# Gated cross-attention residual, then FP8-quantised gated feed-forward, over eight rows

A Trainium2 kernel in raw Bass, and a series of changes to it. Each change is traced through the code, then its result is given.

The kernel keeps all feed-forward weights in SBUF and processes eight batch rows. Between the tensor engine's matmuls for row b, in its eleven gate and up pairs and its `down` groups, the engines prepare row b + 1: layer norm, scores, softmax, attention, second norm and the quantised `qT`. ScalarE computes the staged norms, exponentials and silu; VectorE computes statistics, the rounding to FP8 values and both residuals; GpSimd zeroes padding, loads weights and takes the inverse roots; the sync queue loads and stores. `ps_gate`, `ps_up`, `ps_down` and `ps_misc` are two banks each, used alternately. Named semaphores, most with counts that grow with the row number, order the hand-overs between engines.

## The inputs

The reference program's inputs, by name, type and shape:

~~~text
x: float32 [8, 256, 1024]
ctx_4096: float32 [8, 256, 1024]
g_xattn: float32 [1]
g_ffn: float32 [1]
L0_ffn_gate_w: float32 [2752, 1024]
L0_ffn_up_w: float32 [2752, 1024]
L0_ffn_down_w: float32 [1024, 2752]
L0_ffn_gate_w_scale: float32 []
L0_ffn_up_w_scale: float32 []
L0_ffn_down_w_scale: float32 []
L0_ffn_gate_in_scale: float32 []
L0_ffn_up_in_scale: float32 []
L0_ffn_down_in_scale: float32 []
~~~

## The kernel

This version passes the check below.

~~~python
from contextlib import ExitStack
import concourse.bass as bass
from concourse import mybir
P = 128
BATCH, SEQ, DIM, INNER = 8, 256, 1024, 2752
TT = SEQ // P
KD = DIM // P
HALVES = DIM // 512
PAIRS = -(-INNER // 256)
KI = 2 * PAIRS
TAIL = INNER - (PAIRS - 1) * 256
DTAIL = INNER - (KI - 1) * P
FULL = PAIRS - 1
EPS = 1e-5
FP8_MAX = 448.0
MIN_NORMAL = 2.0 ** -6
ROUND = 2.0 ** 20
SCORE_SCALE = float(SEQ) ** -0.5
WARM = (56, 20, 150)
def gated_xattn_ffn(nc, x, ctx, ctx_t, scalars, gate_main, gate_tail, up_main, up_tail,
                    down_main, down_tail, out):
    f32, bf16, u16 = mybir.dt.float32, mybir.dt.bfloat16, mybir.dt.uint16
    ALU, ACT, AX = mybir.AluOpType, mybir.ActivationFunctionType, mybir.AxisListType
    es = ExitStack()
    with es:
        def sb(name, shape, dt):
            return es.enter_context(nc.sbuf_tensor(name, shape, dt))
        def ps(name):
            return es.enter_context(nc.psum_tensor(name, [P, 512], f32))
        def sem(name):
            return es.enter_context(nc.semaphore(name))
        w_gate = sb("w_gate", [P, PAIRS, KD, 256], bf16)
        w_up = sb("w_up", [P, PAIRS, KD, 256], bf16)
        w_down = sb("w_down", [P, KI, DIM], bf16)
        hq = sb("hq", [P, KI, SEQ], bf16)
        qT = sb("qT", [P, 2, KD, SEQ], bf16)
        xs = [sb(f"x_row{i}", [P, TT, DIM], f32) for i in range(2)]
        ctx_sb = sb("ctx_sb", [P, TT, DIM], f32)
        ctxT = sb("ctxT", [P, KD, SEQ], f32)
        lnT = sb("lnT", [P, KD, SEQ], f32)
        z = lnT[:, :, :].rearrange("p (s a) n -> p s (a n)", s=2)
        qrow = sb("qrow", [P, 2, DIM], bf16)
        stage = qrow[:, :, :].rearrange("p a n -> p (a n)").bitcast(f32).rearrange("p (s n) -> p s n", s=2)
        probs = stage[:, 1, :].rearrange("p (t c) -> p t c", t=TT)
        zmag = sb("zmag", [P, 2, DIM], bf16)
        act_sb = sb("act_sb", [P, 2, 512], f32)
        hmag = sb("hmag", [P, 2, 512], bf16)
        ident = sb("ident", [P, P], f32)
        ident_b = sb("ident_b", [P, P], bf16)
        sc = sb("sc", [P, 8], f32)
        fac = sb("fac", [P, 8], f32)
        stats = sb("stats", [P, TT, HALVES, 6], f32)
        mv = sb("mv", [P, TT, 2], f32)
        veps = sb("veps", [P, TT], f32)
        rstd = sb("rstd", [P, TT], f32)
        nhalf = sb("nhalf", [P, TT], f32)
        nm = sb("nm", [P, TT], f32)
        rs2 = sb("rs2", [P, TT, 2], f32)
        nm2 = sb("nm2", [P, TT, 2], f32)
        rs2r = sb("rs2r", [P, TT, 2], f32)
        nm2r = sb("nm2r", [P, TT, 2], f32)
        mx = sb("mx", [P, TT], f32)
        nmx = sb("nmx", [P, TT], f32)
        den = sb("den", [P, TT], f32)
        rden = sb("rden", [P, TT], f32)
        ps_gate = [ps("ps_gate0"), ps("ps_gate1")]
        ps_up = [ps("ps_up0"), ps("ps_up1")]
        ps_down = [ps("ps_down0"), ps("ps_down1")]
        ps_misc = [ps("ps_misc0"), ps("ps_misc1")]
        s_scal = sem("scalars_loaded")
        s_x = [[sem(f"x_loaded{i}_{t}") for t in range(TT)] for i in range(2)]
        s_ctx = sem("ctx_loaded")
        s_ctxt = sem("ctxT_loaded")
        s_wgu = [sem(f"gate_up_weights{p}") for p in range(PAIRS)]
        s_wd = [sem(f"down_weights{h}") for h in range(2)]
        s_store = [sem(f"out_stored{t}") for t in range(TT)]
        s_pad = sem("padding_zeroed")
        s_ident = sem("identity_zeroed")
        s_const = sem("constants_ready")
        s_tanh = sem("tanh_ready")
        s_fac = sem("factors_ready")
        s_var = sem("variance_ready")
        s_rstd = sem("rstd_ready")
        s_nm1 = sem("norm1_ready")
        s_staged = sem("ln_staged")
        s_lnx = sem("ln_transposed")
        s_lne = sem("lnT_written")
        s_score = sem("scores_done")
        s_max = sem("max_ready")
        s_exp = sem("exp_done")
        s_prob = sem("probs_ready")
        s_att = sem("attended")
        s_x1 = sem("x1_ready")
        s_nm2 = sem("norm2_ready")
        s_zmag = sem("scaled_z_ready")
        s_z = sem("z_ready")
        s_q = sem("q_ready")
        s_qx = sem("q_transposed")
        s_qe = sem("qT_written")
        s_gate = sem("gate_done")
        s_up = sem("up_done")
        s_silu = sem("silu_done")
        s_h = sem("hidden_made")
        s_hq = sem("hidden_quantised")
        s_down = sem("down_done")
        s_out = sem("out_ready")
        s_dve = sem("dve_chain")
        NG = TT * HALVES
        NJ = 2 * TT
        def first(b):
            return isinstance(b, int) and b == 0
        block = es.enter_context(nc.Block())
        @block.sync
        def _(sp):
            sp.dma_start(sc[:, :], scalars.to_broadcast([P, 8])).then_inc(s_scal, 16)
            def load_x(a, t, odd):
                sp.dma_start(xs[odd][:, t, :], x[bass.ds(a, 1), t * P:(t + 1) * P, :].rearrange("o p n -> p (o n)"))\
                    .then_inc(s_x[odd][t], 16)
            def load_ctxt(a):
                sp.dma_start(ctxT[:, :, :], ctx_t[bass.ds(a, 1), :, :, :].rearrange("o p k n -> p (o k) n"))\
                    .then_inc(s_ctxt, 16)
            def load_ctx(a):
                sp.dma_start(ctx_sb[:, :, :], ctx[bass.ds(a, 1), :, :].rearrange("o (t p) n -> p (o t) n", p=P))\
                    .then_inc(s_ctx, 16)
            def store(b, t, odd):
                sp.wait_ge(s_out, NG * b + HALVES * (t + 1))
                sp.dma_start(out[bass.ds(b, 1), t * P:(t + 1) * P, :].rearrange("o p n -> p (o n)"), xs[odd][:, t, :])\
                    .then_inc(s_store[t], 16)
            def row(b, odd, following):
                if following:
                    sp.wait_ge(s_score, TT * b + 2 * TT)
                    load_ctxt(b + 2)
                    sp.wait_ge(s_att, NG * b + 2 * NG)
                    load_ctx(b + 2)
                for t in range(TT):
                    store(b, t, odd)
                    if following:
                        sp.wait_ge(s_store[t], 16 * b + 16)
                        load_x(b + 2, t, odd)
            for t in range(TT):
                load_x(0, t, 0)
            load_ctxt(0)
            load_ctx(0)
            for t in range(TT):
                load_x(1, t, 1)
            sp.wait_ge(s_score, TT)
            load_ctxt(1)
            sp.wait_ge(s_att, NG)
            load_ctx(1)
            with sp.Fori(0, BATCH - 3, 2) as b:
                row(b, 0, True)
                row(b + 1, 1, True)
            row(BATCH - 2, 0, False)
            row(BATCH - 1, 1, False)
            for t in range(TT):
                sp.wait_ge(s_store[t], 16 * BATCH)
        @block.gpsimd
        def _(pool):
            pool.memset(w_gate[:, FULL, :, TAIL:256], 0.0).then_inc(s_pad, 1)
            pool.memset(w_up[:, FULL, :, TAIL:256], 0.0).then_inc(s_pad, 1)
            pool.wait_ge(s_pad, 2)
            pool.memset(w_down[DTAIL:P, KI - 1, :], 0.0).then_inc(s_pad, 1)
            pool.wait_ge(s_pad, 3)
            pool.memset(nhalf[:, :], -0.5).then_inc(s_const, 1)
            pool.memset(ident[:, :], 0.0).then_inc(s_ident, 1)
            pool.memset(ident_b[:, :], 0.0).then_inc(s_ident, 1)
            pool.wait_ge(s_const, 1)
            pool.wait_ge(s_ident, 2)
            for m in (ident, ident_b):
                pool.affine_select(out=m[:, :], in_=m[:, :], compare_op=ALU.not_equal, fill=1.0,
                                   base=0, pattern=[[-1, P]], channel_multiplier=1).then_inc(s_const, 1)
            def inverse_root(n, t):
                pool.wait_ge(s_var, n + 1)
                pool.tensor_tensor(rstd[:, t:t + 1], veps[:, t:t + 1], nhalf[:, t:t + 1], ALU.pow)\
                    .then_inc(s_rstd, 1)
            def load_pair(p):
                pool.dma_start(w_gate[:, p, :, :], gate_main[:, p, :, :]).then_inc(s_wgu[p], 16)
                pool.dma_start(w_up[:, p, :, :], up_main[:, p, :, :]).then_inc(s_wgu[p], 16)
            load_pair(0)
            load_pair(1)
            for t in range(TT):
                inverse_root(t, t)
            for p in range(2, FULL):
                load_pair(p)
            pool.dma_start(w_gate[:, FULL, :, 0:TAIL], gate_tail).then_inc(s_wgu[FULL], 16)
            pool.dma_start(w_up[:, FULL, :, 0:TAIL], up_tail).then_inc(s_wgu[FULL], 16)
            for t in range(TT):
                inverse_root(TT + t, t)
            half = KI // 2
            pool.dma_start(w_down[:, 0:half, :], down_main[:, 0:half, :]).then_inc(s_wd[0], 16)
            pool.dma_start(w_down[:, half:KI - 1, :], down_main[:, half:KI - 1, :]).then_inc(s_wd[1], 16)
            pool.dma_start(w_down[0:DTAIL, KI - 1, :], down_tail).then_inc(s_wd[1], 16)
            with pool.Fori(1, BATCH) as a:
                for n in range(2 * TT):
                    inverse_root(2 * TT * a + n, n % TT)
        @block.scalar
        def _(act):
            act.wait_ge(s_scal, 16)
            act.activation(fac[:, 0:2], sc[:, 0:2], ACT.Tanh).then_inc(s_tanh, 1)
            def ln_stage(a, i, odd):
                t, h = divmod(i, HALVES)
                if h == 0:
                    act.wait_ge(s_nm1, TT * a + t + 1)
                if i >= 2:
                    act.wait_ge(s_lnx, NG * a + i - 1)
                act.activation(stage[:, i % 2, :], xs[odd][:, t, h * 512:(h + 1) * 512], ACT.Identity,
                               bias=nm[:, t:t + 1], scale=rstd[:, t:t + 1]).then_inc(s_staged, 1)
            def ln_evac(a, i):
                t, h = divmod(i, HALVES)
                act.wait_ge(s_lnx, NG * a + i + 1)
                act.activation(lnT[:, 4 * h:4 * h + 4, t * P:(t + 1) * P],
                               ps_misc[i % 2][:, :].rearrange("p (k n) -> p k n", n=P), ACT.Copy)\
                    .then_inc(s_lne, 1)
            def exps(a):
                for t in range(TT):
                    act.wait_ge(s_max, TT * a + t + 1)
                    act.activation(probs[:, t, :], ps_misc[t][:, 0:SEQ], ACT.Exp, bias=nmx[:, t:t + 1],
                                   scale=SCORE_SCALE, accum_out=den[:, t:t + 1]).then_inc(s_exp, 1)
            def make_z(a, j, odd):
                w, t = divmod(j, TT)
                if w == 0:
                    act.wait_ge(s_nm2, TT * a + t + 1)
                if j >= 2:
                    act.wait_ge(s_q, NJ * a + j - 1)
                act.activation(zmag[:, j % 2, :], xs[odd][:, t, :], ACT.Identity,
                               bias=nm2r[:, t, w:w + 1], scale=rs2r[:, t, w:w + 1]).then_inc(s_zmag, 1)
                act.activation(z[:, j % 2, :], xs[odd][:, t, :], ACT.Identity,
                               bias=nm2[:, t, w:w + 1], scale=rs2[:, t, w:w + 1]).then_inc(s_z, 1)
            def q_evac(a, j):
                w, t = divmod(j, TT)
                act.wait_ge(s_qx, NJ * a + j + 1)
                act.activation(qT[:, w, :, t * P:(t + 1) * P],
                               ps_misc[(j + 1) % 2][:, :].bitcast(bf16).rearrange("p (k n) -> p k n", n=P), ACT.Copy)\
                    .then_inc(s_qe, 1)
            def silu(b, p):
                act.wait_ge(s_gate, PAIRS * b + p + 1)
                if p >= 2 or not first(b):
                    act.wait_ge(s_hq, PAIRS * b + p - 1)
                act.activation(act_sb[:, p % 2, :], ps_gate[p % 2][:, :], ACT.Silu,
                               scale=fac[:, 2:3]).then_inc(s_silu, 1)
            for i in range(NG):
                ln_stage(0, i, 0)
            exps(0)
            make_z(0, 0, 0)
            make_z(0, 1, 0)
            make_z(0, 2, 0)
            q_evac(0, 0)
            make_z(0, 3, 0)
            q_evac(0, 1)
            act.wait_ge(s_fac, 1)
            def row(b, odd, following):
                a = b + 1
                for p in range(PAIRS):
                    if following:
                        if p == 1:
                            ln_stage(a, 0, 1 - odd)
                            ln_stage(a, 1, 1 - odd)
                        if p == 2:
                            ln_evac(a, 0)
                            ln_evac(a, 1)
                        if p == 3:
                            ln_stage(a, 2, 1 - odd)
                            ln_stage(a, 3, 1 - odd)
                        if p == 4:
                            ln_evac(a, 2)
                            ln_evac(a, 3)
                        if p == 5:
                            exps(a)
                        if p == 8:
                            make_z(a, 0, 1 - odd)
                        if p == 9:
                            make_z(a, 1, 1 - odd)
                    silu(b, p)
                    if p == 0 and first(b):
                        q_evac(b, 2)
                        q_evac(b, 3)
                if following:
                    make_z(a, 2, 1 - odd)
                    make_z(a, 3, 1 - odd)
                    q_evac(a, 0)
                    q_evac(a, 1)
                    q_evac(a, 2)
                    q_evac(a, 3)
            row(0, 0, True)
            with act.Fori(1, BATCH - 2, 2) as b:
                row(b, 1, True)
                row(b + 1, 0, True)
            row(BATCH - 1, 1, False)
        @block.tensor
        def _(pe):
            pe.wait_ge(s_const, 3)
            def ln_transposes(a, i):
                pe.wait_ge(s_staged, NG * a + i + 1)
                if i >= 2:
                    pe.wait_ge(s_lne, NG * a + i - 1)
                elif not first(a):
                    pe.wait_ge(s_qe, NJ * a)
                for k in range(4):
                    m = pe.transpose(ps_misc[i % 2][:, k * P:(k + 1) * P], stage[:, i % 2, k * P:(k + 1) * P],
                                     ident[:, :])
                m.then_inc(s_lnx, 1)
            def scores(a):
                pe.wait_ge(s_lne, NG * a + NG)
                pe.wait_ge(s_ctxt, 16 * a + 16)
                for t in range(TT):
                    for k in range(KD):
                        m = pe.matmul(ps_misc[t][:, 0:SEQ], lnT[:, k, t * P:(t + 1) * P],
                                      ctxT[:, k, :], start=(k == 0), stop=(k == KD - 1))
                    m.then_inc(s_score, 1)
            def keep_warm(n):
                for _ in range(n):
                    pe.matmul(ps_down[0][:, 0:P], ident_b[:, :], ident_b[:, :], start=True, stop=True)
            def attend(a, g):
                c, h = divmod(g, HALVES)
                if g == 0:
                    pe.wait_ge(s_prob, a + 1)
                    pe.wait_ge(s_ctx, 16 * a + 16)
                if g >= 2:
                    pe.wait_ge(s_x1, NG * a + g - 1)
                for t in range(TT):
                    m = pe.matmul(ps_misc[(g + 1) % 2][:, :], probs[:, t, c * P:(c + 1) * P],
                                  ctx_sb[:, t, h * 512:(h + 1) * 512], start=(t == 0), stop=(t == TT - 1))
                m.then_inc(s_att, 1)
            def q_transposes(a, j):
                pe.wait_ge(s_q, NJ * a + j + 1)
                if j >= 2:
                    pe.wait_ge(s_qe, NJ * a + j - 1)
                else:
                    pe.wait_ge(s_x1, NG * a + NG - 1 + j)
                for k in range(KD):
                    m = pe.transpose(ps_misc[(j + 1) % 2][:, :].bitcast(bf16)[:, k * P:(k + 1) * P],
                                     qrow[:, j % 2, k * P:(k + 1) * P], ident_b[:, :])
                m.then_inc(s_qx, 1)
            def product(b, p, w):
                if p == 0:
                    pe.wait_ge(s_qe, NJ * b + TT * (w + 1))
                if w == 0:
                    pe.wait_ge(s_wgu[p], 32)
                    if p >= 2 or not first(b):
                        pe.wait_ge(s_h, PAIRS * b + p - 1)
                wt, bank, done = ((w_gate, ps_gate, s_gate), (w_up, ps_up, s_up))[w]
                for i in range(2):
                    for k in range(KD):
                        m = pe.matmul(bank[p % 2][:, i * SEQ:(i + 1) * SEQ], wt[:, p, k, i * P:(i + 1) * P],
                                      qT[:, w, k, :], start=(k == 0), stop=(k == KD - 1))
                m.then_inc(done, 1)
            def down(b, g, k0, k1):
                t, h = divmod(g, HALVES)
                if k0 == 0 and (g >= 2 or not first(b)):
                    pe.wait_ge(s_out, NG * b + g - 1)
                for k in range(k0, k1):
                    if g == 0 and k % 2 == 0:
                        pe.wait_ge(s_hq, PAIRS * b + k // 2 + 1)
                    if g == 0 and k == 0:
                        pe.wait_ge(s_wd[0], 16)
                    if g == 0 and k == KI // 2:
                        pe.wait_ge(s_wd[1], 32)
                    m = pe.matmul(ps_down[g % 2][:, :], hq[:, k, t * P:(t + 1) * P],
                                  w_down[:, k, h * 512:(h + 1) * 512], start=(k == 0), stop=(k == KI - 1))
                if k1 == KI:
                    m.then_inc(s_down, 1)
            keep_warm(WARM[0])
            for i in range(NG):
                ln_transposes(0, i)
            scores(0)
            keep_warm(WARM[1])
            for g in range(NG):
                attend(0, g)
            keep_warm(WARM[2])
            q_transposes(0, 0)
            q_transposes(0, 1)
            pe.wait_ge(s_pad, 3)
            def row(b, following):
                a = b + 1
                for p in range(PAIRS):
                    product(b, p, 0)
                    if p == 0 and first(b):
                        q_transposes(b, 2)
                        q_transposes(b, 3)
                    if following:
                        if p == 1:
                            ln_transposes(a, 0)
                            ln_transposes(a, 1)
                        if p == 4:
                            scores(a)
                        if p == 6:
                            attend(a, 2)
                            attend(a, 3)
                    product(b, p, 1)
                    if following:
                        if p == 3:
                            ln_transposes(a, 2)
                            ln_transposes(a, 3)
                        if p == 5:
                            attend(a, 0)
                            attend(a, 1)
                down(b, 0, 0, KI - 2)
                down(b, 1, 0, KI // 2)
                down(b, 0, KI - 2, KI)
                down(b, 1, KI // 2, KI)
                if following:
                    q_transposes(a, 0)
                    q_transposes(a, 1)
                down(b, 2, 0, KI)
                if following:
                    q_transposes(a, 2)
                down(b, 3, 0, KI)
                if following:
                    q_transposes(a, 3)
            row(0, True)
            with pe.Fori(1, BATCH - 1) as b:
                row(b, True)
            row(BATCH - 1, False)
        @block.vector
        def _(dve):
            marks = [0]
            def mark(ins):
                marks[0] += 1
                ins.then_inc(s_dve, 1)
                return marks[0]
            def need(n):
                dve.wait_ge(s_dve, n)
            def fence():
                need(marks[0])
                dve.sem_clear(s_dve)
                marks[0] = 0
            dve.wait_ge(s_scal, 16)
            need(mark(dve.reciprocal(fac[:, 5:8], sc[:, 5:8])))
            dve.scalar_tensor_tensor(out=fac[:, 2:3], in0=sc[:, 2:3], scalar=-1.0, in1=sc[:, 5:6],
                                     op0=ALU.mult, op1=ALU.mult)
            need(mark(dve.scalar_tensor_tensor(out=fac[:, 3:4], in0=sc[:, 3:4], scalar=sc[:, 6:7], in1=fac[:, 7:8],
                                               op0=ALU.mult, op1=ALU.mult)))
            need(mark(dve.tensor_scalar(fac[:, 3:4], fac[:, 3:4], -1.0, None, ALU.mult)))
            dve.wait_ge(s_tanh, 1)
            dve.scalar_tensor_tensor(out=fac[:, 4:5], in0=sc[:, 4:5], scalar=sc[:, 7:8], in1=fac[:, 1:2],
                                     op0=ALU.mult, op1=ALU.mult).then_inc(s_fac, 1)
            dve.wait_ge(s_fac, 1)
            def tile_stats(t, h, odd):
                return mark(dve.bn_stats(stats[:, t, h, :], xs[odd][:, t, h * 512:(h + 1) * 512]))
            def aggregate(t):
                return mark(dve.bn_aggr(mv[:, t, :], stats[:, t, :, :].rearrange("p h s -> p (h s)")))
            def variance(t):
                dve.tensor_scalar(veps[:, t:t + 1], mv[:, t:t + 1, 1], EPS, None, ALU.add).then_inc(s_var, 1)
            def ln1_stats(a, t, odd):
                dve.wait_ge(s_x[odd][t], 8 * a + 16 - 8 * odd)
                for h in range(HALVES):
                    n = tile_stats(t, h, odd)
                need(n)
                need(aggregate(t))
                variance(t)
            def norm1(a, t):
                dve.wait_ge(s_rstd, 2 * TT * a + t + 1)
                dve.scalar_tensor_tensor(out=nm[:, t:t + 1], in0=mv[:, t:t + 1, 0], scalar=-1.0,
                                         in1=rstd[:, t:t + 1], op0=ALU.mult, op1=ALU.mult).then_inc(s_nm1, 1)
            def norm2(a, t):
                dve.wait_ge(s_rstd, 2 * TT * a + TT + t + 1)
                n = mark(dve.tensor_scalar(rs2[:, t, :], fac[:, 5:7], rstd[:, t:t + 1], None, ALU.mult))
                need(n)
                n = mark(dve.tensor_scalar(nm2[:, t, :], rs2[:, t, :], mv[:, t:t + 1, 0], -1.0, ALU.mult, ALU.mult))
                dve.tensor_scalar(rs2r[:, t, :], rs2[:, t, :], ROUND, None, ALU.mult)
                need(n)
                dve.tensor_scalar(nm2r[:, t, :], nm2[:, t, :], ROUND, None, ALU.mult).then_inc(s_nm2, 1)
            def maxima(a, t):
                dve.wait_ge(s_score, TT * a + t + 1)
                need(mark(dve.reduce_max(mx[:, t:t + 1], ps_misc[t][:, 0:SEQ], AX.X)))
                dve.tensor_scalar(nmx[:, t:t + 1], mx[:, t:t + 1], -SCORE_SCALE, None, ALU.mult).then_inc(s_max, 1)
            def normalise(a, t):
                dve.wait_ge(s_exp, TT * a + t + 1)
                need(mark(dve.reciprocal(rden[:, t:t + 1], den[:, t:t + 1])))
                last = dve.tensor_scalar(probs[:, t, :], probs[:, t, :], rden[:, t:t + 1], None, ALU.mult)
                if t == TT - 1:
                    last.then_inc(s_prob, 1)
            def residual1(a, g, odd):
                c, h = divmod(g, HALVES)
                dve.wait_ge(s_att, NG * a + g + 1)
                at = xs[odd][:, c, h * 512:(h + 1) * 512]
                return dve.scalar_tensor_tensor(out=at, in0=ps_misc[(g + 1) % 2][:, :], scalar=fac[:, 0:1], in1=at,
                                                op0=ALU.mult, op1=ALU.add).then_inc(s_x1, 1)
            def attended(a, t, odd):
                for h in range(HALVES):
                    residual1(a, t * HALVES + h, odd)
                dve.wait_ge(s_x1, NG * a + HALVES * (t + 1))
                for h in range(HALVES):
                    n = tile_stats(t, h, odd)
                need(n)
                need(aggregate(t))
                variance(t)
            at = {}
            def hidden_product(b, p):
                dve.wait_ge(s_silu, PAIRS * b + p + 1)
                dve.wait_ge(s_up, PAIRS * b + p + 1)
                v = act_sb[:, p % 2, :]
                dve.scalar_tensor_tensor(out=v, in0=ps_up[p % 2][:, :], scalar=fac[:, 3:4], in1=v,
                                         op0=ALU.mult, op1=ALU.mult).then_inc(s_h, 1)
            def hidden_exponent(b, p):
                dve.wait_ge(s_h, PAIRS * b + p + 1)
                high = act_sb[:, p % 2, :].bitcast(u16).rearrange("p (n two) -> p n two", two=2)[:, :, 1]
                at["exponent"] = mark(dve.tensor_scalar(hmag[:, p % 2, :].bitcast(u16), high, 0x7F80, 0x0040,
                                                        ALU.bitwise_and, ALU.bitwise_or))
            def hidden_range(p):
                need(at["exponent"])
                m = hmag[:, p % 2, :]
                at["magnitude"] = mark(dve.tensor_scalar(m, m, 1.5 * MIN_NORMAL, 1.5 * 2.0 ** 8, ALU.max, ALU.min))
            def hidden_add(p):
                need(at["magnitude"])
                v = act_sb[:, p % 2, :]
                at["sum"] = mark(dve.scalar_tensor_tensor(out=v, in0=hmag[:, p % 2, :], scalar=ROUND, in1=v,
                                                          op0=ALU.mult, op1=ALU.add))
            def hq_pair(p):
                return hq[:, 2 * p:2 * p + 2, :].rearrange("p a n -> p (a n)")
            def hidden_subtract(b, p):
                if p == 0 and not first(b):
                    dve.wait_ge(s_down, NG * b)
                need(at["sum"])
                at["rounded"] = mark(dve.scalar_tensor_tensor(out=hq_pair(p), in0=hmag[:, p % 2, :], scalar=-ROUND,
                                                              in1=act_sb[:, p % 2, :], op0=ALU.mult, op1=ALU.add))
            def hidden_clip(p):
                need(at["rounded"])
                dve.tensor_scalar(hq_pair(p), hq_pair(p), FP8_MAX, -FP8_MAX, ALU.min, ALU.max).then_inc(s_hq, 1)
            row_at = {}
            def row_exponent(a, j):
                dve.wait_ge(s_zmag, NJ * a + j + 1)
                m = zmag[:, j % 2, :].bitcast(u16)
                row_at["exponent", j] = mark(dve.tensor_scalar(m, m, 0x7F80, 0x0040, ALU.bitwise_and, ALU.bitwise_or))
            def row_add(a, j):
                dve.wait_ge(s_z, NJ * a + j + 1)
                need(row_at["exponent", j])
                v = z[:, j % 2, :]
                row_at["sum", j] = mark(dve.scalar_tensor_tensor(
                    out=v, in0=zmag[:, j % 2, :], scalar=1.5 * MIN_NORMAL * ROUND, in1=v, op0=ALU.max, op1=ALU.add))
            def row_subtract(a, j):
                if j >= 2:
                    dve.wait_ge(s_qx, NJ * a + j - 1)
                need(row_at["sum", j])
                row_at["rounded", j] = mark(dve.scalar_tensor_tensor(
                    out=qrow[:, j % 2, :], in0=zmag[:, j % 2, :], scalar=1.5 * MIN_NORMAL * ROUND, in1=z[:, j % 2, :],
                    op0=ALU.max, op1=ALU.subtract))
            def row_clip(j):
                need(row_at["rounded", j])
                dve.tensor_scalar(qrow[:, j % 2, :], qrow[:, j % 2, :], FP8_MAX, -FP8_MAX, ALU.min, ALU.max)\
                    .then_inc(s_q, 1)
            def residual2(b, g, odd):
                t, h = divmod(g, HALVES)
                dve.wait_ge(s_down, NG * b + g + 1)
                at = xs[odd][:, t, h * 512:(h + 1) * 512]
                dve.scalar_tensor_tensor(out=at, in0=ps_down[g % 2][:, :], scalar=fac[:, 4:5], in1=at,
                                         op0=ALU.mult, op1=ALU.add).then_inc(s_out, 1)
            for t in range(TT):
                ln1_stats(0, t, 0)
            for t in range(TT):
                norm1(0, t)
            for i in range(NG):
                t, h = divmod(i, HALVES)
                dve.wait_ge(s_lnx, i + 1)
                dve.tensor_copy(lnT[:, 4 * h:4 * h + 4, t * P:(t + 1) * P],
                                ps_misc[i % 2][:, :].rearrange("p (k n) -> p k n", n=P)).then_inc(s_lne, 1)
            for t in range(TT):
                maxima(0, t)
            for t in range(TT):
                normalise(0, t)
            attended(0, 0, 0)
            norm2(0, 0)
            attended(0, 1, 0)
            norm2(0, 1)
            row_exponent(0, 0)
            row_add(0, 0)
            row_exponent(0, 1)
            row_subtract(0, 0)
            row_add(0, 1)
            row_clip(0)
            row_subtract(0, 1)
            row_exponent(0, 2)
            row_clip(1)
            row_add(0, 2)
            row_exponent(0, 3)
            row_subtract(0, 2)
            row_add(0, 3)
            row_clip(2)
            row_subtract(0, 3)
            row_clip(3)
            def row(b, odd, following):
                fence()
                a = b + 1
                for p in range(PAIRS):
                    if following:
                        if p == 0:
                            ln1_stats(a, 0, 1 - odd)
                            norm1(a, 0)
                        if p == 4:
                            for t in range(TT):
                                maxima(a, t)
                        if p == 6:
                            for t in range(TT):
                                attended(a, t, 1 - odd)
                    hidden_product(b, p)
                    if following and p == 2:
                        norm1(a, 1)
                    if p >= 1:
                        hidden_subtract(b, p - 1)
                    hidden_exponent(b, p)
                    if p >= 1:
                        hidden_clip(p - 1)
                    hidden_range(p)
                    if following:
                        if p == 1:
                            ln1_stats(a, 1, 1 - odd)
                        if p == 6:
                            for t in range(TT):
                                norm2(a, t)
                        if p == 4:
                            for t in range(TT):
                                normalise(a, t)
                        if p == 8:
                            row_exponent(a, 0)
                        if p == 9:
                            row_add(a, 0)
                        if p == 10:
                            row_exponent(a, 1)
                    hidden_add(p)
                    if following and p == 9:
                        row_subtract(a, 0)
                if following:
                    row_clip(0)
                hidden_subtract(b, PAIRS - 1)
                hidden_clip(PAIRS - 1)
                if following:
                    row_add(a, 1)
                    row_subtract(a, 1)
                    row_exponent(a, 2)
                    row_clip(1)
                residual2(b, 0, odd)
                if following:
                    row_add(a, 2)
                    row_exponent(a, 3)
                    row_subtract(a, 2)
                residual2(b, 1, odd)
                if following:
                    row_add(a, 3)
                    row_clip(2)
                    row_subtract(a, 3)
                    row_clip(3)
                residual2(b, 2, odd)
                residual2(b, 3, odd)
            row(0, 0, True)
            with dve.Fori(1, BATCH - 2, 2) as b:
                row(b, 1, True)
                row(b + 1, 0, True)
            row(BATCH - 1, 1, False)
def kernel(x, ctx_4096, g_xattn, g_ffn, L0_ffn_gate_w, L0_ffn_up_w, L0_ffn_down_w, L0_ffn_gate_w_scale,
           L0_ffn_up_w_scale, L0_ffn_down_w_scale, L0_ffn_gate_in_scale, L0_ffn_up_in_scale, L0_ffn_down_in_scale):
    import numpy as np
    import concourse.bacc as bacc
    from concourse.bass_utils import run_bass_kernel_spmd
    def up_pairs(w):
        w = np.asarray(w)
        main = w[:FULL * 256].reshape(FULL, 256, KD, P).transpose(3, 0, 2, 1)
        tail = w[FULL * 256:].reshape(TAIL, KD, P).transpose(2, 1, 0)
        return np.ascontiguousarray(main), np.ascontiguousarray(tail)
    gate_main, gate_tail = up_pairs(L0_ffn_gate_w)
    up_main, up_tail = up_pairs(L0_ffn_up_w)
    down = np.asarray(L0_ffn_down_w)
    down_main = np.ascontiguousarray(down[:, :(KI - 1) * P].reshape(DIM, KI - 1, P).transpose(2, 1, 0))
    down_tail = np.ascontiguousarray(down[:, (KI - 1) * P:].transpose(1, 0))
    ctx = np.ascontiguousarray(np.asarray(ctx_4096))
    ctx_t = np.ascontiguousarray(ctx.reshape(BATCH, SEQ, KD, P).transpose(0, 3, 2, 1))
    scalars = np.concatenate([np.asarray(s).reshape(1, 1) for s in (
        g_xattn, g_ffn, L0_ffn_gate_w_scale, L0_ffn_up_w_scale, L0_ffn_down_w_scale,
        L0_ffn_gate_in_scale, L0_ffn_up_in_scale, L0_ffn_down_in_scale)], axis=1)
    nc = bacc.Bacc("TRN2", target_bir_lowering=False, num_devices=1)
    arrays, args = {}, []
    for name, a in (("x", np.ascontiguousarray(np.asarray(x))), ("ctx", ctx), ("ctx_t", ctx_t), ("scalars", scalars),
                    ("gate_main", gate_main), ("gate_tail", gate_tail), ("up_main", up_main),
                    ("up_tail", up_tail), ("down_main", down_main), ("down_tail", down_tail)):
        arrays[name] = a
        args.append(nc.dram_tensor(name, a.shape, mybir.dt.from_np(a.dtype), kind="ExternalInput").ap())
    args.append(nc.dram_tensor("out", (BATCH, SEQ, DIM), mybir.dt.float32, kind="ExternalOutput").ap())
    gated_xattn_ffn(nc, *args)
    r = run_bass_kernel_spmd(nc, [arrays], core_ids=[0])
    return r.results[0]["out"]
~~~

## The check

Each version is built for the chip and then run in the instruction-level simulator with its race detector on. The run must end, and the outputs must be finite and agree with the reference within bounds. A version can fail by a data race (a PSUM bank conflict among them), a semaphore race, a deadlock, NaN or inf, wrong values, a read of memory that it has not written, or a refusal by the build. The simulator fills memory that was never written with NaN and refuses most reads of bytes that still belong to an earlier tile.

## Change 1, to the kernel above

~~~diff
--- before.py
+++ after.py
@@ -156,11 +156,8 @@
                 sp.wait_ge(s_store[t], 16 * BATCH)
         @block.gpsimd
         def _(pool):
-            pool.memset(w_gate[:, FULL, :, TAIL:256], 0.0).then_inc(s_pad, 1)
-            pool.memset(w_up[:, FULL, :, TAIL:256], 0.0).then_inc(s_pad, 1)
-            pool.wait_ge(s_pad, 2)
             pool.memset(w_down[DTAIL:P, KI - 1, :], 0.0).then_inc(s_pad, 1)
-            pool.wait_ge(s_pad, 3)
+            pool.wait_ge(s_pad, 1)
             pool.memset(nhalf[:, :], -0.5).then_inc(s_const, 1)
             pool.memset(ident[:, :], 0.0).then_inc(s_ident, 1)
             pool.memset(ident_b[:, :], 0.0).then_inc(s_ident, 1)
@@ -245,8 +242,8 @@
             make_z(0, 1, 0)
             make_z(0, 2, 0)
             q_evac(0, 0)
+            q_evac(0, 1)
             make_z(0, 3, 0)
-            q_evac(0, 1)
             act.wait_ge(s_fac, 1)
             def row(b, odd, following):
                 a = b + 1
@@ -339,10 +336,16 @@
                     if p >= 2 or not first(b):
                         pe.wait_ge(s_h, PAIRS * b + p - 1)
                 wt, bank, done = ((w_gate, ps_gate, s_gate), (w_up, ps_up, s_up))[w]
-                for i in range(2):
+                for i in range(2 if p < FULL else 1):
                     for k in range(KD):
                         m = pe.matmul(bank[p % 2][:, i * SEQ:(i + 1) * SEQ], wt[:, p, k, i * P:(i + 1) * P],
                                       qT[:, w, k, :], start=(k == 0), stop=(k == KD - 1))
+                if p == FULL and w == 0:
+                    for k in range(KD):
+                        m = pe.matmul(ps_gate[p % 2][0:DTAIL, SEQ:2 * SEQ], w_gate[:, p, k, P:TAIL], qT[:, 0, k, :],
+                                      start=(k == 0), stop=(k == KD - 1))
+                        pe.matmul(ps_up[p % 2][DTAIL:2 * DTAIL, SEQ:2 * SEQ], w_up[:, p, k, P:TAIL], qT[:, 1, k, :],
+                                  start=(k == 0), stop=(k == KD - 1))
                 m.then_inc(done, 1)
             def down(b, g, k0, k1):
                 t, h = divmod(g, HALVES)
@@ -369,12 +372,14 @@
             keep_warm(WARM[2])
             q_transposes(0, 0)
             q_transposes(0, 1)
-            pe.wait_ge(s_pad, 3)
+            pe.wait_ge(s_pad, 1)
             def row(b, following):
                 a = b + 1
                 for p in range(PAIRS):
-                    product(b, p, 0)
+                    if p != 1 or not first(b):
+                        product(b, p, 0)
                     if p == 0 and first(b):
+                        product(b, 1, 0)
                         q_transposes(b, 2)
                         q_transposes(b, 3)
                     if following:
@@ -489,9 +494,18 @@
             def hidden_product(b, p):
                 dve.wait_ge(s_silu, PAIRS * b + p + 1)
                 dve.wait_ge(s_up, PAIRS * b + p + 1)
-                v = act_sb[:, p % 2, :]
-                dve.scalar_tensor_tensor(out=v, in0=ps_up[p % 2][:, :], scalar=fac[:, 3:4], in1=v,
-                                         op0=ALU.mult, op1=ALU.mult).then_inc(s_h, 1)
+                if p < FULL:
+                    v = act_sb[:, p % 2, :]
+                    dve.scalar_tensor_tensor(out=v, in0=ps_up[p % 2][:, :], scalar=fac[:, 3:4], in1=v,
+                                             op0=ALU.mult, op1=ALU.mult).then_inc(s_h, 1)
+                else:
+                    v = act_sb[:, p % 2, 0:SEQ]
+                    dve.scalar_tensor_tensor(out=v, in0=ps_up[p % 2][:, 0:SEQ], scalar=fac[:, 3:4], in1=v,
+                                             op0=ALU.mult, op1=ALU.mult)
+                    v = act_sb[0:DTAIL, p % 2, SEQ:2 * SEQ]
+                    dve.scalar_tensor_tensor(out=v, in0=ps_up[p % 2][DTAIL:2 * DTAIL, SEQ:2 * SEQ],
+                                             scalar=fac[0:DTAIL, 3:4], in1=v, op0=ALU.mult, op1=ALU.mult)\
+                        .then_inc(s_h, 1)
             def hidden_exponent(b, p):
                 dve.wait_ge(s_h, PAIRS * b + p + 1)
                 high = act_sb[:, p % 2, :].bitcast(u16).rearrange("p (n two) -> p n two", two=2)[:, :, 1]
~~~

The change drops the zero padding of w_gate and w_up, computes the last pair's half-width tail by narrow matmuls into ps_gate and ps_up, and reorders some first-row work. Two things are to be checked: whether every ps_gate element that silu reads in the last pair is written and its unused rows cannot affect down, and whether the ps_up tail matmuls are ordered against hidden_product's reads.

In the last pair p is 10, so the banks are `ps_gate[0]` and `ps_up[0]`. The `i` loop writes columns 0:256 of `ps_gate[0]` on 128 rows, and the narrow matmuls write columns 256:512 on rows 0:64, using weight columns `P:TAIL`, so no line reads the weight columns that are no longer zeroed. Rows 64:128 there keep pair 8's finite products, so silu reads only written elements. Those rows end, clipped to ±448, in rows 64:128 of `hq[:, 21, :]`. `w_down[DTAIL:P, KI - 1, :]` is zero there and `pe.wait_ge(s_pad, 1)` covers its memset, so they add nothing.

The up tail is written inside `product(b, 10, 0)`, after its wait for `s_h` at 11*b + 9, when `hidden_product` of pair 8 has read the bank. `s_up` is raised by the later `product(b, 10, 1)`. The Trainium skill's page "PSUM — Partial Sum Buffer" states that matmuls complete in program order and that a starting matmul clears bits, not data. `hidden_product` waits for `s_up` at 11*b + 11, so it reads the finished tail.

In row 0, `product(0, 1, 0)` fills the unused `ps_gate[1]`, and `q_evac(0, 1)` needs `q_transposes(0, 1)` and so `row_clip(1)`, which VectorE issues before its first use of `make_z(0, 3, 0)`.

Verdict: it passes the check.

Result: the version passed the check.

## Change 2, on top of change 1

~~~diff
--- before.py
+++ after.py
@@ -209,10 +209,11 @@
                                ps_misc[i % 2][:, :].rearrange("p (k n) -> p k n", n=P), ACT.Copy)\
                     .then_inc(s_lne, 1)
             def exps(a):
+                act.wait_ge(s_max, a + 1)
                 for t in range(TT):
-                    act.wait_ge(s_max, TT * a + t + 1)
-                    act.activation(probs[:, t, :], ps_misc[t][:, 0:SEQ], ACT.Exp, bias=nmx[:, t:t + 1],
-                                   scale=SCORE_SCALE, accum_out=den[:, t:t + 1]).then_inc(s_exp, 1)
+                    e = act.activation(probs[:, t, :], ps_misc[0][:, t * SEQ:(t + 1) * SEQ], ACT.Exp,
+                                       bias=nmx[:, t:t + 1], scale=SCORE_SCALE, accum_out=den[:, t:t + 1])
+                e.then_inc(s_exp, 1)
             def make_z(a, j, odd):
                 w, t = divmod(j, TT)
                 if w == 0:
@@ -235,8 +236,14 @@
                     act.wait_ge(s_hq, PAIRS * b + p - 1)
                 act.activation(act_sb[:, p % 2, :], ps_gate[p % 2][:, :], ACT.Silu,
                                scale=fac[:, 2:3]).then_inc(s_silu, 1)
-            for i in range(NG):
-                ln_stage(0, i, 0)
+            ln_stage(0, 0, 0)
+            ln_stage(0, 1, 0)
+            ln_evac(0, 0)
+            ln_stage(0, 2, 0)
+            ln_evac(0, 1)
+            ln_stage(0, 3, 0)
+            ln_evac(0, 2)
+            ln_evac(0, 3)
             exps(0)
             make_z(0, 0, 0)
             make_z(0, 1, 0)
~~~

The change makes exps wait once on s_max, read both score tiles from ps_misc[0] and signal s_exp once, and adds ln_evac calls to the scalar engine's prologue. Two things are to be checked: whether exps agrees with scores, maxima and normalise on score placement and on s_max and s_exp counts, and whether each prologue block of lnT has one writer and one s_lne increment.

`scores` puts tile t in `ps_misc[t][:, 0:SEQ]`, and `maxima(a, t)` writes `nmx[:, t:t + 1]` and raises `s_max` once per t. The new `exps` waits once, for `a + 1`, which is 1 in row 0, so `maxima(0, 0)` alone releases it. After one 256-column activation the loop goes to t = 1, with bias `nmx[:, 1:2]`. That column still needs the second score group, a `reduce_max`, its `need` and a `tensor_scalar`, and no wait joins them to ScalarE. The activation reads a column never written. Its input, `ps_misc[0][:, 256:512]`, holds old transposes besides. Behind it, `s_exp` rises once while `normalise(0, 1)` wants 2.

Each prologue block of `lnT` has two writers, `ln_evac(0, i)` and the vector engine's `tensor_copy`, giving eight `s_lne` increments where `scores` expects four. That is an ordering fault, but it starves nothing before `exps`: a count of 4 means one engine has done blocks 0 and 1, so score tile 0 uses written data and `s_max` reaches 1. The read of the unwritten `nmx` column follows.

Verdict: it reads memory that it has not written, or goes out of bounds.

Result: the version read memory that it had not written, or went out of bounds.

~~~text
RuntimeError: Attempt to read data for sbuf tensor nmx (id: 35) accessed memory that's uninitialized
~~~

## Change 3, on top of change 1

~~~diff
--- before.py
+++ after.py
@@ -233,8 +233,13 @@
                 act.wait_ge(s_gate, PAIRS * b + p + 1)
                 if p >= 2 or not first(b):
                     act.wait_ge(s_hq, PAIRS * b + p - 1)
-                act.activation(act_sb[:, p % 2, :], ps_gate[p % 2][:, :], ACT.Silu,
-                               scale=fac[:, 2:3]).then_inc(s_silu, 1)
+                if p < FULL:
+                    act.activation(act_sb[:, p % 2, :], ps_gate[p % 2][:, :], ACT.Silu,
+                                   scale=fac[:, 2:3]).then_inc(s_silu, 1)
+                else:
+                    act.activation(act_sb[:, p % 2, 0:SEQ], ps_gate[p % 2][:, 0:SEQ], ACT.Silu, scale=fac[:, 2:3])
+                    act.activation(act_sb[0:DTAIL, p % 2, SEQ:2 * SEQ], ps_gate[p % 2][0:DTAIL, SEQ:2 * SEQ],
+                                   ACT.Silu, scale=fac[0:DTAIL, 2:3]).then_inc(s_silu, 1)
             for i in range(NG):
                 ln_stage(0, i, 0)
             exps(0)
~~~

The change splits the last pair's silu into a full-height activation over the first SEQ columns and a DTAIL-row activation over the rest. Two things are to be checked: whether the rows of act_sb from DTAIL up that hidden_exponent still reads hold written, finite data that cannot reach the output, and whether the single s_silu increment covers both activations.

For p = 10 the slot is `act_sb[:, 0, :]`, and silu now leaves rows 64:128 of columns 256:512 alone. Pair 8 used the same slot: its silu wrote all 128 rows and its `hidden_add` left finite sums there. `hidden_exponent` of pair 10 reads these, `hidden_range` bounds the magnitude to 384, and `hidden_clip` bounds the result to ±448. It lands in rows 64:128 of `hq[:, 21, :]`, whose weights `w_down[DTAIL:P, KI - 1, :]` are zero, so finite values add nothing. The wait for `s_hq` at 11*b + 9 puts pair 8's last use of the slot before both new activations.

The two activations stand one after the other on ScalarE, and the second carries `.then_inc(s_silu, 1)`. The Trainium skill's page "PSUM — Partial Sum Buffer" calls that queue strict FIFO and says an increment attached to an engine instruction fires on completion. One increment per pair keeps the count at 11*b + 11, for which `hidden_product` waits. It then reads columns 0:256 on all rows and columns 256:512 on rows 0:64, exactly what the two activations wrote.

Verdict: it passes the check.

Result: the version passed the check.

## Change 4, on top of change 3

~~~diff
--- before.py
+++ after.py
@@ -345,12 +345,6 @@
                     for k in range(KD):
                         m = pe.matmul(bank[p % 2][:, i * SEQ:(i + 1) * SEQ], wt[:, p, k, i * P:(i + 1) * P],
                                       qT[:, w, k, :], start=(k == 0), stop=(k == KD - 1))
-                if p == FULL and w == 0:
-                    for k in range(KD):
-                        m = pe.matmul(ps_gate[p % 2][0:DTAIL, SEQ:2 * SEQ], w_gate[:, p, k, P:TAIL], qT[:, 0, k, :],
-                                      start=(k == 0), stop=(k == KD - 1))
-                        pe.matmul(ps_up[p % 2][DTAIL:2 * DTAIL, SEQ:2 * SEQ], w_up[:, p, k, P:TAIL], qT[:, 1, k, :],
-                                  start=(k == 0), stop=(k == KD - 1))
                 m.then_inc(done, 1)
             def down(b, g, k0, k1):
                 t, h = divmod(g, HALVES)
@@ -367,7 +361,6 @@
                                   w_down[:, k, h * 512:(h + 1) * 512], start=(k == 0), stop=(k == KI - 1))
                 if k1 == KI:
                     m.then_inc(s_down, 1)
-            keep_warm(WARM[0])
             for i in range(NG):
                 ln_transposes(0, i)
             scores(0)
~~~

The change deletes the narrow tail matmuls of the last pair from product and the opening keep_warm call. Two things are to be checked: whether the tail regions of ps_gate and ps_up that silu and hidden_product read hold the last pair's products, and whether ln_transposes and the first use of ps_down[0] are correctly ordered without the opening matmuls.

With p = 10 the loop `for i in range(2 if p < FULL else 1)` runs once, so `product` writes only columns 0:256 of `ps_gate[0]` and `ps_up[0]`. No remaining line writes columns 256:512 for this pair. Bank 0 last received them from pair 8 with i = 1, inner channels 2176 to 2303. The `s_gate` and `s_up` increments still come, so silu reads `ps_gate[p % 2][0:DTAIL, SEQ:2 * SEQ]`, channels 2176 to 2239. `hidden_product` multiplies by `ps_up[p % 2][DTAIL:2 * DTAIL, SEQ:2 * SEQ]`, channels 2240 to 2303. All of this is written and finite, but it is the wrong data, and the gate and up channels do not even match each other.

The result is stored as rows 0:64 of `hq[:, 21, :]`, the place of channels 2688 to 2751, and `down` multiplies it by the real weights that `down_tail` loaded.

The opening matmuls ordered nothing: `ln_transposes` waits for `s_staged`, `pe.wait_ge(s_const, 3)` still stands first, and `down` starts `ps_down[0]` with `start=(k == 0)`. So 64 of 2752 hidden channels are wrong in every row, and the output is off.

Verdict: it gives wrong values.

Result: the version gave wrong values.

~~~text
output 0 (8, 256, 1024): relative error 1.599e-01 (under 2e-2 is asked for); farthest at (1, 133, 421): 2.59920072555542 for -4.287827014923096
~~~

## Change 5, on top of change 3

~~~diff
--- before.py
+++ after.py
@@ -156,8 +156,11 @@
                 sp.wait_ge(s_store[t], 16 * BATCH)
         @block.gpsimd
         def _(pool):
+            pool.memset(w_gate[:, FULL, :, TAIL:256], 0.0).then_inc(s_pad, 1)
+            pool.memset(w_up[:, FULL, :, TAIL:256], 0.0).then_inc(s_pad, 1)
+            pool.wait_ge(s_pad, 2)
             pool.memset(w_down[DTAIL:P, KI - 1, :], 0.0).then_inc(s_pad, 1)
-            pool.wait_ge(s_pad, 1)
+            pool.wait_ge(s_pad, 3)
             pool.memset(nhalf[:, :], -0.5).then_inc(s_const, 1)
             pool.memset(ident[:, :], 0.0).then_inc(s_ident, 1)
             pool.memset(ident_b[:, :], 0.0).then_inc(s_ident, 1)
~~~

The change restores the two memsets that zero the padding columns of w_gate and w_up, with the gpsimd waits on s_pad raised to match. Two things are to be checked: whether the w_down memset is ordered before down reads those rows while the tensor engine waits for s_pad at 1, and whether the restored memsets do not conflict with the gate_tail and up_tail loads.

The gpsimd block raises `s_pad` three times, and the `w_down` memset is the third, while the tensor engine waits only for 1 before its rows. Another line carries the order. `pool.wait_ge(s_pad, 3)` stands before the `nhalf` memset and the two `affine_select` calls, and these three are the only increments of `s_const`. The tensor block opens with `pe.wait_ge(s_const, 3)`, so it starts after gpsimd has seen all three memsets complete. Every `down` matmul that reads `w_down[DTAIL:P, KI - 1, :]` follows that wait in the same program, and reads zeros.

The restored memsets write columns 192:256 of `w_gate[:, FULL, :, :]` and `w_up[:, FULL, :, :]`. The loads of `gate_tail` and `up_tail` write columns 0:192, since `TAIL` is 192, so no byte is shared; gpsimd also issues those loads after its own wait for 3. `product` reads columns 0:128 and `P:TAIL`, that is 128:192, in the last pair. The zeroed columns have one writer and no reader, and the values multiplied are those of the version it starts from.

Verdict: it passes the check.

Result: the version passed the check.
